# A change to a kernel

A Trainium2 kernel in raw Bass. Each change is traced through the code before it is run; then its result is given, and at the end why.

## The inputs

From the reference program:

~~~python
kernel_name = 'mk_rec_standalone_d1_rec_r8_0d486d'
~~~

The reference program's inputs, by name, type and shape:

~~~text
r_cont_features: float32 [1024, 20]
r_item_id: int32 [1024]
r_past_interactions: int32 [1024, 10]
r_price_rank: int32 [1024]
r_city: int32 [1024]
r_last_item: int32 [1024]
r_impression_index: int32 [1024]
r_past_interactions_sess: int32 [1024, 30]
r_past_actions_sess: int32 [1024, 30]
r_last_click_item: int32 [1024]
r_last_click_impression: int32 [1024]
r_last_interact_index: int32 [1024]
r_neighbor_prices: float32 [1024, 25]
r_city_platform: int32 [1024]
L0_rec_mask: bool [1024, 10]
L0_rec_emb_item: float32 [62500, 128]
L0_rec_emb_price: float32 [30, 128]
L0_rec_emb_city: float32 [6250, 128]
L0_rec_emb_imp: float32 [30, 128]
L0_rec_emb_act: float32 [10, 128]
L0_rec_emb_cp: float32 [7500, 128]
L0_rec_gru_wih0: float32 [2, 192, 256]
L0_rec_gru_whh0: float32 [2, 192, 64]
L0_rec_gru_bih0: float32 [2, 192]
L0_rec_gru_bhh0: float32 [2, 192]
L0_rec_gru_wih1: float32 [2, 192, 128]
L0_rec_gru_whh1: float32 [2, 192, 64]
L0_rec_gru_bih1: float32 [2, 192]
L0_rec_gru_bhh1: float32 [2, 192]
L0_rec_bn_g: float32 [1920]
L0_rec_bn_b: float32 [1920]
L0_rec_w1: float32 [1852, 1920]
L0_rec_b1: float32 [1852]
L0_rec_w2: float32 [256, 1920]
L0_rec_b2: float32 [256]
L0_rec_wout: float32 [256]
L0_rec_bout: float32 []
~~~

## The kernel

This version passes the check below. Parts that the changes do not touch are left out, as marked.

~~~python
from contextlib import ExitStack
import concourse.bass as bass
from concourse import mybir
ALU = mybir.AluOpType
ACT = mybir.ActivationFunctionType
F32 = mybir.dt.float32
F32R = mybir.dt.float32r
BF16 = mybir.dt.bfloat16
I32 = mybir.dt.int32
U32 = mybir.dt.uint32
P = 128
H = 64
T = 30
B = 1024
BT = B // P
C = 2
CW = B // C
PAIRS = T // 2
PEEL = 3
NPAST = 10
FT = 15
MT = 15
H1 = 1852
N2 = 256
EPS = 1e-5
V_ITEM, V_CITY, V_CP, V_PRICE, V_IMP, V_ACT = 62500, 6250, 7500, 30, 30, 10
SMALL = T + 4
G_ITEM, G_LAST, G_LCI, G_CITY, G_CP, G_POOL = range(6)
# ... lines 29 to 31 left out
N_CONT, N_NEIGH = 20, 25
def rec_kernel(nc, d, out):
    xT_dram = nc.dram_tensor("session_x_T", (T, P, B), F32, kind="Internal").ap()
    h0_dram = nc.dram_tensor("layer0_h_T", (T, P, B), F32, kind="Internal").ap()
    small_dram = nc.dram_tensor("small_ids", (SMALL, B), BF16, kind="Internal").ap()
    ctx = ExitStack()
    with ctx:
        def sb(name, shape, dt=F32):
            return ctx.enter_context(nc.sbuf_tensor(name, shape, dt))
        def sem(name):
            return ctx.enter_context(nc.semaphore(name))
# ... lines 43 to 47 left out
        wx = [sb(f"wx{l}", [P, 2, 3, H]) for l in range(2)]
        wa = sb("wa", [P, 2, 3, H])
        wh = [sb(f"wh{l}", [P, 3, 2 * H]) for l in range(2)]
        bih = sb("bih", [P, 2, 3])
        bhh = sb("bhh", [P, 2, 3])
        brz = sb("brz", [P, 2, 3])
        act_T = sb("act_T", [P, V_ACT])
        act_tab = sb("act_tab", [64, 3, 2 * H], BF16)
        emb_s = sb("emb_s", [30, 2, P])
        emb_tab = sb("emb_tab", [90, 2, P], BF16)
        bn1 = sb("bn1", [P, 2, FT])
        bn2 = sb("bn2", [P, 2, MT + 1])
        b1 = sb("b1", [P, MT])
        b2 = sb("b2", [P, 2])
        wout = sb("wout", [P, 2])
        bout = sb("bout", [1, 1])
        prime = sb("prime", [1, 12])
        NCOL = T + NPAST + 5
        ids = sb("ids", [P, NCOL * BT], I32)
        ids_ok = sb("ids_ok", [P, NCOL * BT], I32)
        ids_now = sb("ids_now", [P, 2, 2 * BT], I32)
        other = sb("other", [P, B])
        mv1 = sb("mv1", [P, FT, 2])
# ... lines 71 to 79 left out
        with nc.sbuf_tensor("XH", [P, FT, B], F32) as XH:
            pass
        x_lo = sb("x_lo", [P, FT, B], F32R)
        with ExitStack() as gru:
            def gb(name, shape, dt=F32):
                return gru.enter_context(nc.sbuf_tensor(name, shape, dt))
            h = gb("h", [P, C, CW])
            r = gb("r", [P, C, CW])
            z = gb("z", [P, C, CW])
            n = gb("n", [P, C, CW])
            onehot = gb("onehot", [64, 2, B], BF16)
            act_rows = gb("act_rows", [64, 2, B], BF16)
            E = gb("E", [P, 6, BT, P])
            work = gb("work", [P, 14 * B])
        x_hi = sb("x_hi", [P, FT, B], F32R)
        h1 = sb("h1", [P, 2, B])
        w_hi = sb("w_hi", [P, 2, FT, P], F32R)
        w_lo = sb("w_lo", [P, 2, FT, P], F32R)
        xs = work[:, 0:4 * B].rearrange("p (par f b) -> p par f b", par=2, f=2)
        xe = work[:, 4 * B:8 * B].rearrange("p (par f b) -> p par f b", par=2, f=2)
        ring = work[:, 8 * B:12 * B].rearrange("p (par f t e) -> p par f t e", par=2, f=2, t=BT)
        t_buf = work[:, 12 * B:13 * B].rearrange("p (c b) -> p c b", c=C)
        zh = work[:, 13 * B:14 * B].rearrange("p (c b) -> p c b", c=C)
        small_i = w1r[0:SMALL, 0, 0:8, :].rearrange("p a b -> p (a b)").bitcast(I32)
        small_f = XH[0:SMALL, 0, :]
        small_g = XH[0:SMALL, 1, :]
        small_b = XH[0:SMALL, 2, 0:B // 2].bitcast(BF16)
        ids_neg = XH[:, 3, 0:NCOL * BT]
        part_rest = XH[0:V_ACT, 4, 0:2 * 6 * H].rearrange("p (k n) -> p k n", k=2)
        part = XH[0:V_ACT, 5, 0:3 * 6 * H // 2].bitcast(BF16).rearrange("p (k n) -> p k n", k=3)
        emb_rest = XH[0:30, 9, 0:2 * 2 * P].rearrange("p (k e n) -> p k e n", k=2, e=2)
        emb_part = XH[0:30, 10, 0:3 * P].bitcast(BF16).rearrange("p (k e n) -> p k e n", k=3, e=2)
        feat_rows = XH[0:90, 6:8, :].rearrange("p a b -> p (a b)").bitcast(BF16).rearrange("p (k b) -> p k b", k=4)
        feat_oh = XH[0:90, 12:14, :].rearrange("p a b -> p (a b)").bitcast(BF16).rearrange("p (k b) -> p k b", k=4)
# ... lines 114 to 118 left out
        ps = ctx.enter_context(nc.psum_tensor("ps", [P, 8, CW], F32))
        ps_r, ps_z, ps_xn = ps[:, 0:2, :], ps[:, 2:4, :], ps[:, 4:6, :]
        ps_hn, ps_t = ps[:, 6, :], ps[:, 7, :]
# ... lines 122 to 125 left out
        s_dve = sem("dve_setup")
# ... lines 127 to 130 left out
        s_fgath = sem("features_gathered")
        s_fring = sem("past_column_gathered")
        s_fpool = sem("past_column_pooled")
# ... lines 134 to 140 left out
        s_px = sem("input_products_done")
        s_pr, s_phn, s_pz = sem("r_product"), sem("hn_product"), sem("z_product")
        s_r, s_z, s_n = sem("r_gate"), sem("z_gate"), sem("n_gate")
        s_t1, s_t2, s_zh, s_zc, s_m, s_h = (sem("r_times_hn"), sem("n_argument"), sem("z_times_h"),
                                            sem("banks_free"), sem("n_part"), sem("h_new"))
        s_hs = [sem(f"h_stored{c}") for c in range(C)]
        s_max = sem("session_max")
        s_ft, s_fe = sem("feature_product"), sem("feature_evacuated")
        s_frow = sem("feature_rows_loaded")
        s_foh = sem("feature_onehots")
        s_fx = sem("feature_vector_ops")
        s_sq = sem("feature_square")
        s_sqp = sem("feature_square_summed")
# ... lines 154 to 175 left out
        N_W = 19
        L1N = 2 * T
        def col(j):
            return ids_ok[:, j * BT:(j + 1) * BT]
        block = ctx.enter_context(nc.Block())
        @block.sync
        def _(sp):
# ... lines 183 to 185 left out
            for dst, src in ((ident[:], d["ident"]), (cmp_act[:], d["cmp_act"]), (cmp_emb[:], d["cmp_emb"]),
# ... lines 187 to 190 left out
                sp.dma_start(dst, src).then_inc(s_pre_w, 16)
            sp.wait_ge(s_dve, 1)
            for l in range(2):
                for f in range(2):
                    sp.dma_start(wh[l][f * H:(f + 1) * H, :, f * H:(f + 1) * H], d[f"whh{l}"][f]).then_inc(s_pre_w, 16)
            sp.wait_ge(s_idok, 4)
            sp.dma_start(small_dram, small_b).then_inc(s_small, 16)
            sp.wait_ge(s_tabps, 2)
            for k in range(3):
                for f in range(2):
                    sp.dma_start(act_tab[32 * f + 10 * k:32 * f + 10 * k + 10, :, f * H:(f + 1) * H],
                                 part[:, k, :].rearrange("p (f g n) -> p f g n", f=2, g=3)[:, f]).then_inc(s_parts, 16)
                sp.dma_start(emb_tab[30 * k:30 * k + 30, :, :], emb_part[:, k, :, :]).then_inc(s_parts, 16)
            def load_x(S, par):
                sp.dma_start(xs[:, par, 0, :], xT_dram[S]).then_inc(s_xs[par], 16)
                sp.dma_start(xs[:, par, 1, :], xT_dram[T - 1 - S]).then_inc(s_xs[par], 16)
            def load_actions(S, par):
                sp.dma_start(act_rows[0:32, par, :], small_dram[S].partition_broadcast(32)).then_inc(s_ar[par], 16)
                sp.dma_start(act_rows[32:64, par, :], small_dram[T - 1 - S].partition_broadcast(32)).then_inc(s_ar[par], 16)
            def load1(S, par):
                sp.dma_start(xs[:, par, 0, :], h0_dram[S]).then_inc(s_xs[par], 16)
                sp.dma_start(xs[:, par, 1, :], h0_dram[T - 1 - S]).then_inc(s_xs[par], 16)
            def store_h(S):
                for c in range(C):
                    sp.wait_ge(s_h, 2 * S + c + 3)
                    sp.dma_start(h0_dram[S, 0:H, c * CW:(c + 1) * CW], h[0:H, c, :]).then_inc(s_hs[c], 16)
                    sp.dma_start(h0_dram[T - 1 - S, H:P, c * CW:(c + 1) * CW], h[H:P, c, :]).then_inc(s_hs[c], 16)
            sp.wait_ge(s_small, 16)
            load_actions(0, 0)
            sp.wait_ge(s_xd[0], 33)
            load_x(0, 0)
            with sp.Fori(0, (T // 2 - PEEL) // 2) as i:
                for u in range(2):
                    S = i * 2 + u
                    sp.wait_ge(s_px, S * 2 + 2)
                    sp.sem_inc(s_tick_sp, 1)
                    sp.wait_ge(s_oh, S + 1)
                    load_actions(S + 1, (u + 1) % 2)
                    store_h(S)
                    sp.wait_ge(s_xd[(u + 1) % 2], (i + (u + 1) // 2) * 32 + 33)
                    load_x(S + 1, (u + 1) % 2)
            sp.wait_ge(s_xd[0], 32 * 8 + 1)
            sp.wait_ge(s_xd[1], 32 * 7 + 1)
            with sp.Fori((T // 2 - PEEL) // 2, T // 2 - 1) as i:
                for u in range(2):
                    S = i * 2 + u
                    sp.wait_ge(s_px, S * 2 + 2)
                    sp.sem_inc(s_tick_sp, 1)
                    sp.wait_ge(s_oh, S + 1)
                    load_actions(S + 1, (u + 1) % 2)
                    load_x(S + 1, (u + 1) % 2)
                    store_h(S)
            sp.wait_ge(s_px, 2 * (T - 2) + 2)
            sp.wait_ge(s_oh, T - 1)
# ... lines 245 to 252 left out
            with sp.Fori(0, T // 2 - 1) as i:
                for u in range(2):
                    S = i * 2 + u
# ... lines 256 to 286 left out
        def _(pool):
            pool.wait_ge(s_idok, 3)
            def gather(dst, idx, table, done):
                pool.indirect_dma_start(dst, None, table,
                                        bass.IndirectOffsetOnAxis(ap=idx.bitcast(U32), axis=0)).then_inc(done, 16)
            def gather_pair(j, par, first=False):
                nc.gpsimd.tensor_copy(ids_now[:, par, :], ids_ok[:, bass.ds(j * (2 * BT), 2 * BT)]).then_inc(s_now, 1)
                pool.wait_ge(s_now, j + 1)
                pool.sem_inc(s_tick_pool, 1)
                for f in range(2):
                    for b in range(BT):
                        gather(ring[:, par, f, b, :], ids_now[:, par, f * BT + b:f * BT + b + 1], d["emb_item"],
                               s_gath[par])
            gather_pair(0, 0)
            gather_pair(1, 1)
            with pool.Fori(1, PAIRS // 2) as i:
                for u in range(2):
                    j = i * 2 + u
                    pool.wait_ge(s_t, (j - 1) * 4)
                    gather_pair(j, u)
            pool.wait_ge(s_t, (PAIRS - 2) * 4)
            gather_pair(PAIRS - 1, 0)
            at = T + NPAST
            for slot, table in ((G_ITEM, "emb_item"), (G_LAST, "emb_item"), (G_LCI, "emb_item"),
                                (G_CITY, "emb_city"), (G_CP, "emb_cp")):
                for b in range(BT):
                    gather(E[:, slot, b, :], col(at + slot)[:, b:b + 1], d[table], s_fgath)
            for b in range(BT):
                gather(E[:, G_POOL, b, :], col(T)[:, b:b + 1], d["emb_item"], s_fring)
            pool.wait_ge(s_t, PAIRS * 4)
            with pool.Fori(1, NPAST) as k:
                pool.wait_ge(s_fpool, k)
                nc.gpsimd.tensor_copy(ids_now[:, 1, 0:BT], ids_ok[:, bass.ds((k + T) * BT, BT)]).then_inc(s_fnow, 1)
                pool.wait_ge(s_fnow, k)
                pool.sem_inc(s_tick_pool, 1)
                for b in range(BT):
                    gather(ring[:, 1, 0, b, :], ids_now[:, 1, b:b + 1], d["emb_item"], s_fring)
        @block.tensor
        def _(pe):
            pe.wait_ge(s_pre_w, 16 * N_W)
            pe.wait_ge(s_dve, 5)
            nc.tensor.matmul(ps_hn[0:V_ACT, 0:384], act_T[:], wa[:].rearrange("p f g n -> p (f g n)"),
                             start=True, stop=True).then_inc(s_tabps, 1)
            def transpose_quarter(q, par, w_gath, w_ev):
                if q == 0:
                    pe.wait_ge(s_gath[par], w_gath)
                pe.wait_ge(s_ev, w_ev)
                f, half = q // 2, q % 2
                for k in range(4):
                    last = nc.tensor.transpose(ps_t[:, k * P:(k + 1) * P], ring[:, par, f, 4 * half + k, :], ident[:])
                last.then_inc(s_t, 1)
            def x_product(l, c, par, N):
                pe.wait_ge(s_zc, N + 1)
                for g, bank in enumerate((ps_r, ps_z, ps_xn)):
                    for f in range(2):
                        last = nc.tensor.matmul(bank[f * H:(f + 1) * H, c, :], wx[l][:, f, g, :],
                                                xs[:, par, f, c * CW:(c + 1) * CW], start=True,
                                                stop=(l == 1 and g == 2), skip_group_check=True)
                if l == 0:
                    for g, bank in enumerate((ps_r, ps_z, ps_xn)):
                        last = nc.tensor.matmul(bank[:, c, :], act_tab[:, g, :],
                                                onehot[:, par, c * CW:(c + 1) * CW], start=False, stop=(g == 2),
                                                skip_group_check=True)
                last.then_inc(s_px, 1)
            def h_product(l, c, N):
                pe.wait_ge(s_h, N + 1 + 2 * l)
                nc.tensor.matmul(ps_r[:, c, :], wh[l][:, 0, :], h[:, c, :], start=False, stop=True,
                                 skip_group_check=True).then_inc(s_pr, 1)
                pe.wait_ge(s_t1, N + 1)
                nc.tensor.matmul(ps_hn, wh[l][:, 2, :], h[:, c, :], start=True, stop=True).then_inc(s_phn, 1)
                nc.tensor.matmul(ps_z[:, c, :], wh[l][:, 1, :], h[:, c, :], start=False, stop=True,
                                 skip_group_check=True).then_inc(s_pz, 1)
            for j in range(PEEL):
                for q in range(4):
                    transpose_quarter(q, j % 2, 256 * (j // 2 + 1), 4 * j + q + 1)
            pe.wait_ge(s_parts, 16 * 9)
            with pe.Fori(0, (T // 2 - PEEL) // 2) as i:
                for u in range(2):
                    S = i * 2 + u
                    j, jp = S + PEEL, (u + PEEL) % 2
                    wg = (i + (u + PEEL) // 2 + 1) * 256
                    pe.wait_ge(s_xs[u], (i + 1) * 32)
                    pe.wait_ge(s_oh, S + 1)
# ... lines 370 to 377 left out
            with pe.Fori((T // 2 - PEEL) // 2, T // 2) as i:
                for u in range(2):
                    S = i * 2 + u
# ... lines 381 to 385 left out
            with pe.Fori(T // 2, T) as i:
                for u in range(2):
                    S = i * 2 + u
                    pe.wait_ge(s_xs[u], (i + 1) * 32)
                    for c in range(C):
                        x_product(1, c, u, S * 2 + c)
                        h_product(1, c, S * 2 + c)
            pe.wait_ge(s_fgath, 16 * BT * 5)
            pe.wait_ge(s_fpool, NPAST)
            pe.wait_ge(s_max, 2 * T + 2)
            for k, (slot, x) in enumerate(FEATURES):
# ... lines 397 to 421 left out
            def dense1(m, par, w_m1e):
                pe.wait_ge(s_lo, m + 1)
                pe.wait_ge(s_m1e, w_m1e)
                for half in range(2):
# ... lines 426 to 434 left out
                    last.then_inc(s_m1, 1)
            def dense2(w_norm, slot, w_w2, rhs, start=False, stop=False):
                pe.wait_ge(s_norm, w_norm)
                pe.wait_ge(s_w2[slot], w_w2)
                for m2 in range(2):
                    for half in range(2):
                        last = nc.tensor.matmul(ps[:, 2 * m2 + half, :], w2r[:, slot, m2 * P:(m2 + 1) * P],
                                                rhs[:, half * CW:(half + 1) * CW], start=start, stop=stop,
                                                skip_group_check=True)
                last.then_inc(s_m2, 1)
# ... lines 445 to 459 left out
        def _(act):
            act.wait_ge(s_pre_w, 16 * N_W)
            act.wait_ge(s_dve, 5)
            def evacuate(j, q, par):
                act.wait_ge(s_t, j * 4 + q + 1)
                nc.scalar.activation(xe[:, par, q // 2, (q % 2) * CW:(q % 2 + 1) * CW], ps_t, ACT.Copy).then_inc(s_ev, 1)
            def store_pair(j, par):
                act.wait_ge(s_ev, j * 4 + 5)
                act.dma_start(xT_dram[j], xe[:, par, 0, :]).then_inc(s_xd[par], 16)
                act.dma_start(xT_dram[T - 1 - j], xe[:, par, 1, :]).then_inc(s_xd[par], 16)
            def gates(l, c, N):
                act.wait_ge(s_pr, N + 1)
                nc.scalar.activation(r[:, c, :], ps_r[:, c, :], ACT.Sigmoid, bias=brz[:, l, 0:1]).then_inc(s_r, 1)
                act.wait_ge(s_pz, N + 1)
                nc.scalar.activation(z[:, c, :], ps_z[:, c, :], ACT.Sigmoid, bias=brz[:, l, 1:2]).then_inc(s_z, 1)
            def new(l, c, N):
                act.wait_ge(s_t2, N + 1)
                nc.scalar.activation(n[:, c, :], t_buf[:, c, :], ACT.Tanh, bias=bih[:, l, 2:3]).then_inc(s_n, 1)
            for j in range(PEEL):
                if j >= 2:
                    act.wait_ge(s_xd[j % 2], 32 * (j // 2) + 1)
                for q in range(4):
                    evacuate(j, q, j % 2)
                store_pair(j, j % 2)
            with act.Fori(0, (T // 2 - PEEL) // 2) as i:
                for u in range(2):
                    S = i * 2 + u
                    j, jp = S + PEEL, (u + PEEL) % 2
                    act.wait_ge(s_xd[jp], (i + (u + PEEL) // 2) * 32 + 1)
                    evacuate(j, 0, jp)
                    gates(0, 0, S * 2)
                    evacuate(j, 1, jp)
                    new(0, 0, S * 2)
                    evacuate(j, 2, jp)
                    gates(0, 1, S * 2 + 1)
                    evacuate(j, 3, jp)
                    store_pair(j, jp)
                    new(0, 1, S * 2 + 1)
            for l, first, end in ((0, (T // 2 - PEEL) // 2, T // 2), (1, T // 2, T)):
                with act.Fori(first, end) as i:
                    for u in range(2):
                        for c in range(C):
                            gates(l, c, i * 4 + 2 * u + c)
                            new(l, c, i * 4 + 2 * u + c)
            for k, (slot, x) in enumerate(FEATURES):
                act.wait_ge(s_ft, k + 1)
                bk = 2 * (k % 4)
                nc.scalar.activation(XH[:, x, :], ps[:, bk:bk + 2, :].rearrange("p a b -> p (a b)"), ACT.Copy)\
                    .then_inc(s_fe, 1)
            act.wait_ge(s_fe, 10)
            for k in range(6):
                if k:
                    act.wait_ge(s_sqp, k)
                nc.scalar.activation(sq, XH[:, k, :], ACT.Square).then_inc(s_sq, 1)
            act.wait_ge(s_oth, 64)
            nc.scalar.activation(other[R_CONT2:R_CONT2 + N_CONT, :], other[R_CONT:R_CONT + N_CONT, :], ACT.Square)\
# ... lines 516 to 520 left out
            def split_hi(m, par, w_w1, w_m1):
                act.wait_ge(s_w1[par], w_w1)
                if w_m1 is not None:
                    act.wait_ge(s_m1, w_m1)
                nc.scalar.activation(w_hi[:, par], w1r[:, par], ACT.Copy).then_inc(s_hi, 1)
            split_hi(0, 0, 16, None)
            for k in range(FT):
                nc.scalar.activation(XH[:, k, :], XH[:, k, :], ACT.Identity, bias=std[:, k:k + 1],
                                     scale=ac[:, 0, k:k + 1]).then_inc(s_xhi, 1)
                act.wait_ge(s_xhi, 2 * k + 1)
                nc.scalar.activation(x_hi[:, k, :], XH[:, k, :], ACT.Copy).then_inc(s_xhi, 1)
            split_hi(1, 1, 16, None)
            def deviation(par, w_bn):
                act.wait_ge(s_bn, w_bn)
                nc.scalar.activation(fold2[:, par, 0:1], fold2[:, par, 0:1], ACT.Sqrt).then_inc(s_dev, 1)
            def relu1(m, par):
                act.wait_ge(s_m2, m)
                for half in range(2):
                    act.wait_ge(s_m1, m * 2 + half + 1)
                    act.sem_inc(s_tick_act, 1)
                    nc.scalar.activation(h1[:, par, half * CW:(half + 1) * CW], ps[:, 4 + 2 * par + half, :], ACT.Relu,
                                         bias=b1[:, bass.ds(m, 1)]).then_inc(s_m1e, 1)
                deviation(par, m * 7 + 10)
            deviation(0, 3)
# ... lines 545 to 551 left out
            for m in range(2):
                for half in range(2):
                    nc.scalar.activation(h2[:, m, half * CW:(half + 1) * CW], ps[:, 2 * m + half, :], ACT.Relu,
                                         bias=b2[:, m:m + 1]).then_inc(s_m2e, 1)
            act.wait_ge(s_y, 1)
            nc.scalar.activation(y, ps[0:1, 4:6, :].rearrange("p a b -> p (a b)"), ACT.Sigmoid, bias=bout[:])\
                .then_inc(s_ye, 1)
        @block.vector
        def _(dve):
            V = nc.vector
            for l in range(2):
                last = V.memset(wh[l][:], 0.0)
            last.then_inc(s_dve, 1)
            V.memset(act_tab[:], 0.0)
            V.memset(ones[:], 1.0)
            V.memset(h[:], 0.0).then_inc(s_h, 2)
            V.memset(prime[:, 0:1], 0.0).then_inc(s_zc, 2)
            V.memset(prime[:, 1:2], 0.0).then_inc(s_t1, 1)
            V.memset(prime[:, 2:3], 0.0).then_inc(s_ev, 1)
            for c in range(C):
                V.memset(prime[:, 6 + c:7 + c], 0.0).then_inc(s_hs[c], 1)
                V.memset(prime[:, 10 + c:11 + c], 0.0).then_inc(s_m1e, 1)
                V.memset(prime[:, 8 + c:9 + c], 0.0).then_inc(s_xd[c], 1)
            V.memset(prime[:, 5:6], 0.0).then_inc(s_fpool, 1)
            V.memset(prime[:, 3:4], 0.0).then_inc(s_px, 2)
            V.memset(XH[:, X_SESS, :], -3.0e38).then_inc(s_max, 2)
            dve.wait_ge(s_ids, 48)
            n_item = (T + NPAST + 3) * BT
            ranges = ((0, n_item, V_ITEM), (n_item, n_item + BT, V_CITY), (n_item + BT, n_item + 2 * BT, V_CP))
            for a, b, v in ranges:
                last = V.tensor_scalar(ids_neg[:, a:b], ids[:, a:b], 0.0, float(v), ALU.is_lt, ALU.mult)
            V.tensor_scalar(small_f, small_i, 0.0, small_lim[:, 0:1], ALU.is_lt, ALU.mult).then_inc(s_idok, 1)
            dve.wait_ge(s_idok, 1)
            V.tensor_tensor(ids_neg, ids[:], ids_neg, ALU.add)
            V.tensor_tensor(small_g, small_i, small_f, ALU.add).then_inc(s_idok, 1)
            dve.wait_ge(s_idok, 2)
            for a, b, v in ranges:
                last = V.tensor_scalar(ids_ok[:, a:b], ids_neg[:, a:b], 0.0, float(v - 1), ALU.max, ALU.min)
            last.then_inc(s_idok, 1)
            V.tensor_scalar(small_b, small_g, 0.0, small_lim[:, 1:2], ALU.max, ALU.min).then_inc(s_idok, 1)
            dve.wait_ge(s_pre_w, 16 * N_W)
            V.tensor_tensor(brz[:], bih[:], bhh[:], ALU.add).then_inc(s_dve, 4)
            dve.wait_ge(s_tabps, 1)
            count = [5]
            def link(ins):
                ins.then_inc(s_dve, 1)
                count[0] += 1
                dve.wait_ge(s_dve, count[0])
            for parts, rest, src in ((part, part_rest, ps_hn[0:V_ACT, 0:384]), (emb_part, emb_rest, emb_s[:])):
                link(V.tensor_copy(parts[:, 0], src))
                link(V.tensor_tensor(rest[:, 0], src, parts[:, 0], ALU.subtract))
                link(V.tensor_copy(parts[:, 1], rest[:, 0]))
                link(V.tensor_tensor(rest[:, 1], rest[:, 0], parts[:, 1], ALU.subtract))
                link(V.tensor_copy(parts[:, 2], rest[:, 1]))
            V.memset(prime[:, 4:5], 0.0).then_inc(s_tabps, 1)
            def build_onehot(S, par, w_rows):
                dve.wait_ge(s_ar[par], w_rows)
                dve.wait_ge(s_px, S * 2)
                V.tensor_scalar(onehot[:, par, :], act_rows[:, par, :], cmp_act[:], None, ALU.is_equal).then_inc(s_oh, 1)
            def cell(l, c, N, w_store):
                dve.wait_ge(s_r, N + 1)
                dve.wait_ge(s_phn, N + 1)
                V.scalar_tensor_tensor(t_buf[:, c, :], ps_hn, bhh[:, l, 2:3], r[:, c, :], ALU.add, ALU.mult)\
                    .then_inc(s_t1, 1)
                dve.wait_ge(s_t1, N + 2)
                V.tensor_tensor(t_buf[:, c, :], t_buf[:, c, :], ps_xn[:, c, :], ALU.add).then_inc(s_t2, 1)
                dve.wait_ge(s_z, N + 1)
                V.tensor_tensor(zh[:, c, :], z[:, c, :], h[:, c, :], ALU.mult).then_inc(s_zh, 1)
                dve.wait_ge(s_zh, N + 1)
                V.tensor_scalar(z[:, c, :], z[:, c, :], -1.0, 1.0, ALU.mult, ALU.add).then_inc(s_zc, 1)
                dve.wait_ge(s_zc, N + 3)
                dve.wait_ge(s_n, N + 1)
                V.tensor_tensor(n[:, c, :], n[:, c, :], z[:, c, :], ALU.mult).then_inc(s_m, 1)
                dve.wait_ge(s_m, N + 1)
                if w_store is not None:
                    dve.wait_ge(s_hs[c], w_store)
                V.tensor_tensor(h[:, c, :], n[:, c, :], zh[:, c, :], ALU.add).then_inc(s_h, 1)
            build_onehot(0, 0, 32)
            with dve.Fori(0, T // 2 - 1) as i:
                for u in range(2):
                    S = i * 2 + u
                    cell(0, 0, S * 2, S * 32 + 1)
                    build_onehot(S + 1, (u + 1) % 2, (i + (u + 1) // 2 + 1) * 32)
                    cell(0, 1, S * 2 + 1, S * 32 + 1)
            cell(0, 0, 2 * (T - 2), 32 * (T - 2) + 1)
            build_onehot(T - 1, 1, 32 * (T // 2))
            cell(0, 1, 2 * (T - 2) + 1, 32 * (T - 2) + 1)
            for c in range(C):
                cell(0, c, 2 * (T - 1) + c, 32 * (T - 1) + 1)
            for c in range(C):
                dve.wait_ge(s_hs[c], 32 * T + 1)
            V.memset(h[:], 0.0).then_inc(s_h, 2)
            def cell_max(c, N):
                cell(1, c, N, None)
                dve.wait_ge(s_h, N + 5)
                dve.wait_ge(s_max, N - (2 * T - 2))
                V.tensor_tensor(XH[:, X_SESS, c * CW:(c + 1) * CW], XH[:, X_SESS, c * CW:(c + 1) * CW],
                                h[:, c, :], ALU.max).then_inc(s_max, 1)
            with dve.Fori(T // 2, T // 2 + NPAST - 1) as i:
                for u in range(2):
                    for c in range(C):
                        cell_max(c, i * 4 + 2 * u + c)
                dve.wait_ge(s_fring, (i - (T // 2 - 2)) * (16 * BT))
                dve.wait_ge(s_fpool, i - (T // 2 - 1))
                V.tensor_tensor(E[:, G_POOL], E[:, G_POOL], ring[:, 1, 0], ALU.max).then_inc(s_fpool, 1)
            with dve.Fori(T // 2 + NPAST - 1, T) as i:
                for u in range(2):
                    for c in range(C):
                        cell_max(c, i * 4 + 2 * u + c)
            V.memset(other[:], 0.0).then_inc(s_c2, 1)
            dve.wait_ge(s_frow, 64)
            V.tensor_scalar(feat_oh[:, :, :], feat_rows[:, :, :], cmp_emb[:], None, ALU.is_equal).then_inc(s_foh, 1)
            dve.wait_ge(s_fe, 10)
            dve.wait_ge(s_foh, 1)
            for o, a, b in ((X_INTER, X_ITEM, X_POOL), (X_ILAST, X_ITEM, X_LAST), (X_ILC, X_ITEM, X_LCI),
                            (X_IMPL, X_IMP, X_LII)):
                last = V.tensor_tensor(XH[:, o, :], XH[:, a, :], XH[:, b, :], ALU.mult)
            last.then_inc(s_fx, 1)
            dve.wait_ge(s_sqp, 6)
            V.tensor_copy(s_sb, ps[0:1, 0:2, :].rearrange("p a b -> p (a b)"))
            V.tensor_copy(srow[:, 1, :], ps[0:1, 2:4, :].rearrange("p a b -> p (a b)")).then_inc(s_sum, 1)
            dve.wait_ge(s_sum, 1)
            V.tensor_tensor(srow[:, 0, :], s_sb, s_sb, ALU.mult).then_inc(s_fx, 1)
            dve.wait_ge(s_fx, 2)
            V.tensor_tensor(srow[:, 2, :], srow[:, 0, :], srow[:, 1, :], ALU.subtract).then_inc(s_fx, 1)
            dve.wait_ge(s_fx, 3)
            V.tensor_scalar(srow[:, 2, :], srow[:, 2, :], 0.5, None, ALU.mult).then_inc(s_sum, 1)
            def stats(src, k):
                for half in range(2):
                    last = V.bn_stats(st[:, k, half, :], src[:, half * CW:(half + 1) * CW])
                return last
            def fold(mv, bn, count, w):
                V.tensor_scalar(tmp[:, 0:count], mv[:, 0:count, 1], EPS, None, ALU.add).then_inc(s_fx, 1)
                dve.wait_ge(s_sqrt, 1 if w == 6 else 2)
                V.reciprocal(std[:, 0:count], tmp[:, 0:count]).then_inc(s_fx, 1)
                dve.wait_ge(s_fx, w + 1)
                V.tensor_tensor(ac[:, 0, 0:count], std[:, 0:count], bn[:, 0, 0:count], ALU.mult).then_inc(s_fx, 1)
                dve.wait_ge(s_fx, w + 2)
                V.tensor_tensor(ac[:, 1, 0:count], ac[:, 0, 0:count], mv[:, 0:count, 0], ALU.mult).then_inc(s_fx, 1)
                dve.wait_ge(s_fx, w + 3)
                V.tensor_tensor(std[:, 0:count], bn[:, 1, 0:count], ac[:, 1, 0:count], ALU.subtract).then_inc(s_fx, 1)
            for k in range(FT):
                last = stats(XH[:, k, :], k)
# ... lines 695 to 701 left out
            def split_lo(m, par, w_m1):
                if w_m1 is not None:
                    dve.wait_ge(s_m1, w_m1)
                dve.wait_ge(s_hi, m + 1)
                V.tensor_tensor(w_lo[:, par], w1r[:, par], w_hi[:, par], ALU.subtract).then_inc(s_lo, 1)
            def normalise(par, m, src, col, at):
                for half in range(2):
                    if m is not None:
                        dve.wait_ge(s_m1e, m * 2 + half + 3)
                    last = V.bn_stats(st2[:, par, half, :], src[:, half * CW:(half + 1) * CW])
                last.then_inc(s_bn, 1)
                dve.wait_ge(s_bn, at + 1)
                dve.sem_inc(s_tick_dve, 1)
                V.bn_aggr(mv2[:, par, :], st2[:, par].rearrange("p a b -> p (a b)")).then_inc(s_bn, 1)
                dve.wait_ge(s_bn, at + 2)
                V.tensor_scalar(fold2[:, par, 0:1], mv2[:, par, 1:2], EPS, None, ALU.add).then_inc(s_bn, 1)
                dve.wait_ge(s_dev, 1 if m is None else m + 2)
                V.reciprocal(fold2[:, par, 1:2], fold2[:, par, 0:1]).then_inc(s_bn, 1)
                dve.wait_ge(s_bn, at + 4)
                V.tensor_tensor(fold2[:, par, 2:3], fold2[:, par, 1:2], bn2[:, 0, col], ALU.mult).then_inc(s_bn, 1)
                dve.wait_ge(s_bn, at + 5)
                V.tensor_tensor(fold2[:, par, 3:4], fold2[:, par, 2:3], mv2[:, par, 0:1], ALU.mult).then_inc(s_bn, 1)
                dve.wait_ge(s_bn, at + 6)
                V.tensor_tensor(fold2[:, par, 4:5], bn2[:, 1, col], fold2[:, par, 3:4], ALU.subtract).then_inc(s_bn, 1)
                dve.wait_ge(s_bn, at + 7)
                V.tensor_scalar(src, src, fold2[:, par, 2:3], fold2[:, par, 4:5], ALU.mult, ALU.add).then_inc(s_norm, 1)
            dve.wait_ge(s_oth2, 48)
            split_lo(0, 0, None)
            for k in range(FT):
                dve.wait_ge(s_xhi, 2 * k + 2)
                V.tensor_tensor(x_lo[:, k, :], XH[:, k, :], x_hi[:, k, :], ALU.subtract).then_inc(s_app, 1)
            split_lo(1, 1, None)
            dve.wait_ge(s_c2, 2)
# ... lines 735 to 741 left out
FEATURES = ((G_ITEM, X_ITEM), (G_POOL, X_POOL), (G_LAST, X_LAST), (G_LCI, X_LCI), (G_CITY, X_CITY), (G_CP, X_CP),
            (0, X_PRICE), (1, X_IMP), (1, X_LCIMP), (1, X_LII))
def kernel(**a):
# ... lines 745 to 749 left out
    def w(name):
        return v["L0_rec_" + name]
    def tiles(x):
        x = x.reshape(B, -1)
        return x.reshape(BT, P, -1).transpose(1, 2, 0)
# ... lines 755 to 763 left out
    def wih(x):
        return x.transpose(2, 0, 1).reshape(x.shape[2], 2, 3, H)
    def gates(x0, x1):
        return np.stack([x.reshape(2, 3, H).transpose(0, 2, 1).reshape(P, 3) for x in (x0, x1)], axis=1)
    def other(x, axis):
        x = np.moveaxis(x, axis, 0)
        res = np.zeros((MT * P + P,) + x.shape[1:], x.dtype)
        res[0:H1] = x[N_CONT:N_CONT + H1]
        o = MT * P
        e = N_CONT + H1
        res[o + R_CONT:o + R_CONT + N_CONT] = x[0:N_CONT]
        for k, dst in enumerate((R_SUM2, R_SQ, R_SECOND)):
            res[o + dst] = x[e + k]
        res[o + R_CONT2:o + R_CONT2 + N_CONT] = x[e + 3:e + 3 + N_CONT]
        res[o + R_NEIGH:o + R_NEIGH + N_NEIGH] = x[e + 3 + N_CONT:]
        return res
# ... lines 780 to 815 left out
    aps = {k: nc.dram_tensor("in_" + k, x.shape, mybir.dt.from_np(x.dtype), kind="ExternalInput").ap()
           for k, x in arrays.items()}
    out = nc.dram_tensor("out", (1, B), F32, kind="ExternalOutput").ap()
# ... lines 819 to 822 left out
~~~

## The check

Each version is built for the chip and then run in the instruction-level simulator with its race detector on. The run must end, and the outputs must be finite and agree with the reference within bounds. A version can fail by a data race, a semaphore race, a deadlock, NaN or inf, wrong values, a read of memory that it has not written, or a refusal by the build. The simulator fills memory that was never written with NaN and refuses most reads of bytes that still belong to an earlier tile. The race detector takes semaphore waits and drains, with what follows from them, as order. Queue order serves between TensorE's matmuls and transposes, except in the row-tile case below; on another engine it does not order a compute instruction's write after an earlier compute instruction's read, whatever the distance. It also counts as data races, when nothing orders them, two engines on one PSUM bank and 32-partition quadrant, reads included; two matmuls from different row tiles of one tiling mode into one bank and quadrant; and two Pool instructions in which different Q7 cores both read or both write the same 16 partitions, the cores being counted from each operand's start partition. A wait on an engine's compute instruction covers its earlier compute instructions. Most reads of SBUF or PSUM bytes last written under another tensor's name are refused, padding included.

## Change 1, to the kernel above

~~~diff
--- before.py
+++ after.py
@@ -51,6 +51,7 @@
         bih = sb("bih", [P, 2, 3])
         bhh = sb("bhh", [P, 2, 3])
         brz = sb("brz", [P, 2, 3])
+        brz_neg = sb("brz_neg", [P, 2, 3])
         act_T = sb("act_T", [P, V_ACT])
         act_tab = sb("act_tab", [64, 3, 2 * H], BF16)
         emb_s = sb("emb_s", [30, 2, P])
@@ -61,7 +62,7 @@
         b2 = sb("b2", [P, 2])
         wout = sb("wout", [P, 2])
         bout = sb("bout", [1, 1])
-        prime = sb("prime", [1, 12])
+        prime = sb("prime", [1, 16])
         NCOL = T + NPAST + 5
         ids = sb("ids", [P, NCOL * BT], I32)
         ids_ok = sb("ids_ok", [P, NCOL * BT], I32)
@@ -84,9 +85,10 @@
             def gb(name, shape, dt=F32):
                 return gru.enter_context(nc.sbuf_tensor(name, shape, dt))
             h = gb("h", [P, C, CW])
-            r = gb("r", [P, C, CW])
-            z = gb("z", [P, C, CW])
-            n = gb("n", [P, C, CW])
+            h_hi = gb("h_hi", [P, C, CW], F32R)
+            h_lo = gb("h_lo", [P, C, CW], F32R)
+            wh_hi = gb("wh_hi", [P, 2, 3, 2 * H], F32R)
+            wh_lo = gb("wh_lo", [P, 2, 3, 2 * H], F32R)
             onehot = gb("onehot", [64, 2, B], BF16)
             act_rows = gb("act_rows", [64, 2, B], BF16)
             E = gb("E", [P, 6, BT, P])
@@ -95,6 +97,7 @@
         h1 = sb("h1", [P, 2, B])
         w_hi = sb("w_hi", [P, 2, FT, P], F32R)
         w_lo = sb("w_lo", [P, 2, FT, P], F32R)
+        r, z, n, zc = (XH[:, k, :].rearrange("p (c b) -> p c b", c=C) for k in (9, 10, 11, 14))
         xs = work[:, 0:4 * B].rearrange("p (par f b) -> p par f b", par=2, f=2)
         xe = work[:, 4 * B:8 * B].rearrange("p (par f b) -> p par f b", par=2, f=2)
         ring = work[:, 8 * B:12 * B].rearrange("p (par f t e) -> p par f t e", par=2, f=2, t=BT)
@@ -144,6 +147,7 @@
         s_t1, s_t2, s_zh, s_zc, s_m, s_h = (sem("r_times_hn"), sem("n_argument"), sem("z_times_h"),
                                             sem("banks_free"), sem("n_part"), sem("h_new"))
         s_hs = [sem(f"h_stored{c}") for c in range(C)]
+        s_hhi, s_hlo, s_wsp = sem("h_high_part"), sem("h_low_part"), sem("recurrent_weights_split")
         s_max = sem("session_max")
         s_ft, s_fe = sem("feature_product"), sem("feature_evacuated")
         s_frow = sem("feature_rows_loaded")
@@ -226,9 +230,9 @@
                     sp.sem_inc(s_tick_sp, 1)
                     sp.wait_ge(s_oh, S + 1)
                     load_actions(S + 1, (u + 1) % 2)
-                    store_h(S)
                     sp.wait_ge(s_xd[(u + 1) % 2], (i + (u + 1) // 2) * 32 + 33)
                     load_x(S + 1, (u + 1) % 2)
+                    store_h(S)
             sp.wait_ge(s_xd[0], 32 * 8 + 1)
             sp.wait_ge(s_xd[1], 32 * 7 + 1)
             with sp.Fori((T // 2 - PEEL) // 2, T // 2 - 1) as i:
@@ -306,11 +310,6 @@
                     gather_pair(j, u)
             pool.wait_ge(s_t, (PAIRS - 2) * 4)
             gather_pair(PAIRS - 1, 0)
-            at = T + NPAST
-            for slot, table in ((G_ITEM, "emb_item"), (G_LAST, "emb_item"), (G_LCI, "emb_item"),
-                                (G_CITY, "emb_city"), (G_CP, "emb_cp")):
-                for b in range(BT):
-                    gather(E[:, slot, b, :], col(at + slot)[:, b:b + 1], d[table], s_fgath)
             for b in range(BT):
                 gather(E[:, G_POOL, b, :], col(T)[:, b:b + 1], d["emb_item"], s_fring)
             pool.wait_ge(s_t, PAIRS * 4)
@@ -321,6 +320,17 @@
                 pool.sem_inc(s_tick_pool, 1)
                 for b in range(BT):
                     gather(ring[:, 1, 0, b, :], ids_now[:, 1, b:b + 1], d["emb_item"], s_fring)
+            at = T + NPAST
+            for slot, table in ((G_ITEM, "emb_item"), (G_LAST, "emb_item"), (G_LCI, "emb_item"),
+                                (G_CITY, "emb_city"), (G_CP, "emb_cp")):
+                for b in range(BT):
+                    gather(E[:, slot, b, :], col(at + slot)[:, b:b + 1], d[table], s_fgath)
+            with pool.Fori(T, 2 * T) as S:
+                for c in range(C):
+                    N = S * 2 + c
+                    pool.wait_ge(s_h, N + 3)
+                    pool.wait_ge(s_z, N + 1)
+                    nc.gpsimd.tensor_tensor(zh[:, c, :], z[:, c, :], h[:, c, :], ALU.mult).then_inc(s_zh, 1)
         @block.tensor
         def _(pe):
             pe.wait_ge(s_pre_w, 16 * N_W)
@@ -337,6 +347,7 @@
                 last.then_inc(s_t, 1)
             def x_product(l, c, par, N):
                 pe.wait_ge(s_zc, N + 1)
+                pe.wait_ge(s_t2, N + 1)
                 for g, bank in enumerate((ps_r, ps_z, ps_xn)):
                     for f in range(2):
                         last = nc.tensor.matmul(bank[f * H:(f + 1) * H, c, :], wx[l][:, f, g, :],
@@ -349,17 +360,26 @@
                                                 skip_group_check=True)
                 last.then_inc(s_px, 1)
             def h_product(l, c, N):
-                pe.wait_ge(s_h, N + 1 + 2 * l)
-                nc.tensor.matmul(ps_r[:, c, :], wh[l][:, 0, :], h[:, c, :], start=False, stop=True,
-                                 skip_group_check=True).then_inc(s_pr, 1)
+                def part(w, rhs, g, bank, start=False, stop=False):
+                    return nc.tensor.matmul(bank, w[:, l, g, :], rhs[:, c, :], start=start, stop=stop,
+                                            skip_group_check=True)
+                pe.wait_ge(s_hhi, N + 1 + 2 * l)
+                for w in (wh_lo, wh_hi):
+                    part(w, h_hi, 0, ps_r[:, c, :])
                 pe.wait_ge(s_t1, N + 1)
-                nc.tensor.matmul(ps_hn, wh[l][:, 2, :], h[:, c, :], start=True, stop=True).then_inc(s_phn, 1)
-                nc.tensor.matmul(ps_z[:, c, :], wh[l][:, 1, :], h[:, c, :], start=False, stop=True,
-                                 skip_group_check=True).then_inc(s_pz, 1)
+                part(wh_lo, h_hi, 2, ps_hn, start=True)
+                part(wh_hi, h_hi, 2, ps_hn)
+                pe.wait_ge(s_hlo, N + 1 + 2 * l)
+                part(wh_hi, h_lo, 0, ps_r[:, c, :], stop=True).then_inc(s_pr, 1)
+                part(wh_hi, h_lo, 2, ps_hn, stop=True).then_inc(s_phn, 1)
+                for w in (wh_lo, wh_hi):
+                    part(w, h_hi, 1, ps_z[:, c, :])
+                part(wh_hi, h_lo, 1, ps_z[:, c, :], stop=True).then_inc(s_pz, 1)
             for j in range(PEEL):
                 for q in range(4):
                     transpose_quarter(q, j % 2, 256 * (j // 2 + 1), 4 * j + q + 1)
             pe.wait_ge(s_parts, 16 * 9)
+            pe.wait_ge(s_wsp, 2)
             with pe.Fori(0, (T // 2 - PEEL) // 2) as i:
                 for u in range(2):
                     S = i * 2 + u
@@ -472,9 +492,14 @@
                 nc.scalar.activation(r[:, c, :], ps_r[:, c, :], ACT.Sigmoid, bias=brz[:, l, 0:1]).then_inc(s_r, 1)
                 act.wait_ge(s_pz, N + 1)
                 nc.scalar.activation(z[:, c, :], ps_z[:, c, :], ACT.Sigmoid, bias=brz[:, l, 1:2]).then_inc(s_z, 1)
+                nc.scalar.activation(zc[:, c, :], ps_z[:, c, :], ACT.Sigmoid, bias=brz_neg[:, l, 1:2], scale=-1.0)\
+                    .then_inc(s_zc, 1)
             def new(l, c, N):
-                act.wait_ge(s_t2, N + 1)
+                act.wait_ge(s_t2, N + 3)
                 nc.scalar.activation(n[:, c, :], t_buf[:, c, :], ACT.Tanh, bias=bih[:, l, 2:3]).then_inc(s_n, 1)
+            def high(l, c, N):
+                act.wait_ge(s_h, N + 3 + 2 * l)
+                nc.scalar.activation(h_hi[:, c, :], h[:, c, :], ACT.Copy).then_inc(s_hhi, 1)
             for j in range(PEEL):
                 if j >= 2:
                     act.wait_ge(s_xd[j % 2], 32 * (j // 2) + 1)
@@ -491,16 +516,19 @@
                     evacuate(j, 1, jp)
                     new(0, 0, S * 2)
                     evacuate(j, 2, jp)
+                    high(0, 0, S * 2)
                     gates(0, 1, S * 2 + 1)
                     evacuate(j, 3, jp)
                     store_pair(j, jp)
                     new(0, 1, S * 2 + 1)
+                    high(0, 1, S * 2 + 1)
             for l, first, end in ((0, (T // 2 - PEEL) // 2, T // 2), (1, T // 2, T)):
                 with act.Fori(first, end) as i:
                     for u in range(2):
                         for c in range(C):
                             gates(l, c, i * 4 + 2 * u + c)
                             new(l, c, i * 4 + 2 * u + c)
+                            high(l, c, i * 4 + 2 * u + c)
             for k, (slot, x) in enumerate(FEATURES):
                 act.wait_ge(s_ft, k + 1)
                 bk = 2 * (k % 4)
@@ -565,7 +593,10 @@
             V.memset(act_tab[:], 0.0)
             V.memset(ones[:], 1.0)
             V.memset(h[:], 0.0).then_inc(s_h, 2)
-            V.memset(prime[:, 0:1], 0.0).then_inc(s_zc, 2)
+            V.memset(h_hi[:], 0.0).then_inc(s_hhi, 2)
+            V.memset(h_lo[:], 0.0).then_inc(s_hlo, 2)
+            V.memset(prime[:, 0:1], 0.0).then_inc(s_t2, 2)
+            V.memset(prime[:, 12:13], 0.0).then_inc(s_zc, 2)
             V.memset(prime[:, 1:2], 0.0).then_inc(s_t1, 1)
             V.memset(prime[:, 2:3], 0.0).then_inc(s_ev, 1)
             for c in range(C):
@@ -590,7 +621,16 @@
             last.then_inc(s_idok, 1)
             V.tensor_scalar(small_b, small_g, 0.0, small_lim[:, 1:2], ALU.max, ALU.min).then_inc(s_idok, 1)
             dve.wait_ge(s_pre_w, 16 * N_W)
-            V.tensor_tensor(brz[:], bih[:], bhh[:], ALU.add).then_inc(s_dve, 4)
+            for l in range(2):
+                last = V.tensor_copy(wh_hi[:, l], wh[l][:])
+            last.then_inc(s_wsp, 1)
+            dve.wait_ge(s_wsp, 1)
+            for l in range(2):
+                last = V.tensor_tensor(wh_lo[:, l], wh[l][:], wh_hi[:, l], ALU.subtract)
+            last.then_inc(s_wsp, 1)
+            V.tensor_tensor(brz[:], bih[:], bhh[:], ALU.add).then_inc(s_dve, 2)
+            dve.wait_ge(s_dve, 3)
+            V.tensor_scalar(brz_neg[:], brz[:], -1.0, None, ALU.mult).then_inc(s_dve, 2)
             dve.wait_ge(s_tabps, 1)
             count = [5]
             def link(ins):
@@ -615,10 +655,10 @@
                     .then_inc(s_t1, 1)
                 dve.wait_ge(s_t1, N + 2)
                 V.tensor_tensor(t_buf[:, c, :], t_buf[:, c, :], ps_xn[:, c, :], ALU.add).then_inc(s_t2, 1)
-                dve.wait_ge(s_z, N + 1)
-                V.tensor_tensor(zh[:, c, :], z[:, c, :], h[:, c, :], ALU.mult).then_inc(s_zh, 1)
+                if l == 0:
+                    dve.wait_ge(s_z, N + 1)
+                    V.tensor_tensor(zh[:, c, :], z[:, c, :], h[:, c, :], ALU.mult).then_inc(s_zh, 1)
                 dve.wait_ge(s_zh, N + 1)
-                V.tensor_scalar(z[:, c, :], z[:, c, :], -1.0, 1.0, ALU.mult, ALU.add).then_inc(s_zc, 1)
                 dve.wait_ge(s_zc, N + 3)
                 dve.wait_ge(s_n, N + 1)
                 V.tensor_tensor(n[:, c, :], n[:, c, :], z[:, c, :], ALU.mult).then_inc(s_m, 1)
@@ -626,35 +666,53 @@
                 if w_store is not None:
                     dve.wait_ge(s_hs[c], w_store)
                 V.tensor_tensor(h[:, c, :], n[:, c, :], zh[:, c, :], ALU.add).then_inc(s_h, 1)
+            def low(l, c, N):
+                dve.wait_ge(s_hhi, N + 3 + 2 * l)
+                V.tensor_tensor(h_lo[:, c, :], h[:, c, :], h_hi[:, c, :], ALU.subtract).then_inc(s_hlo, 1)
             build_onehot(0, 0, 32)
-            with dve.Fori(0, T // 2 - 1) as i:
+            def past_max(k):
+                dve.wait_ge(s_fring, (k + 1) * (16 * BT))
+                dve.wait_ge(s_fpool, k)
+                V.tensor_tensor(E[:, G_POOL], E[:, G_POOL], ring[:, 1, 0], ALU.max).then_inc(s_fpool, 1)
+            with dve.Fori(0, T // 2 - NPAST + 1) as i:
                 for u in range(2):
                     S = i * 2 + u
                     cell(0, 0, S * 2, S * 32 + 1)
                     build_onehot(S + 1, (u + 1) % 2, (i + (u + 1) // 2 + 1) * 32)
+                    low(0, 0, S * 2)
                     cell(0, 1, S * 2 + 1, S * 32 + 1)
+                    low(0, 1, S * 2 + 1)
+            with dve.Fori(T // 2 - NPAST + 1, T // 2 - 1) as i:
+                for u in range(2):
+                    S = i * 2 + u
+                    cell(0, 0, S * 2, S * 32 + 1)
+                    build_onehot(S + 1, (u + 1) % 2, (i + (u + 1) // 2 + 1) * 32)
+                    low(0, 0, S * 2)
+                    cell(0, 1, S * 2 + 1, S * 32 + 1)
+                    low(0, 1, S * 2 + 1)
+                past_max(i - (T // 2 - NPAST))
             cell(0, 0, 2 * (T - 2), 32 * (T - 2) + 1)
             build_onehot(T - 1, 1, 32 * (T // 2))
+            low(0, 0, 2 * (T - 2))
             cell(0, 1, 2 * (T - 2) + 1, 32 * (T - 2) + 1)
+            low(0, 1, 2 * (T - 2) + 1)
             for c in range(C):
                 cell(0, c, 2 * (T - 1) + c, 32 * (T - 1) + 1)
+                low(0, c, 2 * (T - 1) + c)
+            past_max(NPAST - 1)
             for c in range(C):
                 dve.wait_ge(s_hs[c], 32 * T + 1)
             V.memset(h[:], 0.0).then_inc(s_h, 2)
+            V.memset(h_hi[:], 0.0).then_inc(s_hhi, 2)
+            V.memset(h_lo[:], 0.0).then_inc(s_hlo, 2)
             def cell_max(c, N):
                 cell(1, c, N, None)
                 dve.wait_ge(s_h, N + 5)
                 dve.wait_ge(s_max, N - (2 * T - 2))
                 V.tensor_tensor(XH[:, X_SESS, c * CW:(c + 1) * CW], XH[:, X_SESS, c * CW:(c + 1) * CW],
                                 h[:, c, :], ALU.max).then_inc(s_max, 1)
-            with dve.Fori(T // 2, T // 2 + NPAST - 1) as i:
-                for u in range(2):
-                    for c in range(C):
-                        cell_max(c, i * 4 + 2 * u + c)
-                dve.wait_ge(s_fring, (i - (T // 2 - 2)) * (16 * BT))
-                dve.wait_ge(s_fpool, i - (T // 2 - 1))
-                V.tensor_tensor(E[:, G_POOL], E[:, G_POOL], ring[:, 1, 0], ALU.max).then_inc(s_fpool, 1)
-            with dve.Fori(T // 2 + NPAST - 1, T) as i:
+                low(1, c, N)
+            with dve.Fori(T // 2, T) as i:
                 for u in range(2):
                     for c in range(C):
                         cell_max(c, i * 4 + 2 * u + c)
~~~

### Trace

1. The hunks in order.
   - `brz_neg` [P,2,3] is new; `prime` widens to 16.
   - In the GRU stack `r`, `z`, `n` go. `h_hi`, `h_lo` (F32R, 4 KiB each) and `wh_hi`, `wh_lo` (3 KiB each) come.
   - `r, z, n, zc` become views of XH slots 9, 10, 11, 14.
   - Semaphores `s_hhi`, `s_hlo`, `s_wsp` are new.
   - SP: `store_h(S)` moves after `load_x`.
   - Pool: the feature gathers move to the end, and a loop computes `zh` for layer 1.
   - PE: `x_product` also waits on `s_t2`. `h_product` uses three F32R products per gate. There is a wait `s_wsp` 2.
   - ACT: `gates` adds `zc` with `s_zc`; `new` waits `N + 3`; `high` is new.
   - DVE: new memsets, weight split and `brz_neg`. `zh` is computed only when `l == 0`, the `1 - z` instruction is removed, and `low` and `past_max` are new. Memsets of `h_hi` and `h_lo` sit between the layers.

2. Space: the stack loses 12 KiB and gains 14 KiB, so growth is about 2 KiB plus 40 bytes. The total includes tensors left out and cannot be formed.

3. Are the split weights written before use? `tensor_copy(wh_hi[:, l], wh[l][:])` follows `s_pre_w` 16*19. `wh_lo` follows `s_wsp` 1, and PE waits `s_wsp` 2. Both matmul operands are F32R. The bias count is 1 + 2 + 2 = 5, with `wait_ge(s_dve, 3)` between producer and reader, so `count = [5]` still agrees.

4. Do the XH views meet setup data? `emb_rest` and `emb_part` use slots 9 and 10. PE waits `s_parts` 144 before any `x_product` or `h_product`, and ACT writes `r` and `z` only after `s_pr` and `s_pz`. That chain closes it. `feat_oh` is 12:14, disjoint from 14. The value of `X_SESS` is not printed.

5. Are the banks freed correctly? `s_zc` starts at 2 and `s_t2` at 2. At N=0 and 1 both waits pass. At N=2 they need 3, which is `zc` and the xn add of N=0. At N=119 they need 120, the increments of N=117. ACT's `s_zc` follows its reads of `ps_r` and `ps_z`, and `s_t2` follows the read of `ps_xn`. `new` at N waits N+3, which is its own add. The primes on DVE precede ACT's increments through `s_dve` 5.

6. Can the recurrence deadlock? `h_product` N=2 needs `s_hhi` 3 and `s_hlo` 3, from `high(0)` and `low(0)`. `build_onehot(1)` before `low(0)` needs `s_px` 2, which is the prime; at S+1=14 it needs 28, products through step 12. No cycle appears. At N=60 both waits need 63: 62 from layer 0, then 64 from the memset. At N=62 `s_hlo` must be 65, from `low(60)`.

7. Are `h_hi` and `h_lo` overwritten early? `high(N)` follows `gates(N)`, which waited `s_pz`, the last PE read. In `cell`, layer 0 waits `s_z` and layer 1 waits `s_zh` behind `s_z`, so `low(N)` follows those reads too. The next `h` write of the same half comes after `s_phn`, hence after `s_hlo` of the previous one.

8. Pool's `zh`: at N=60 it waits `s_h` 63, met only by the memset's step to 64. At N=62 it waits 65, the end of cell 60, which read the old `zh`. At N=119 it waits 122, the end of cell 117. Operands are SBUF, which GpSimd may read. `z` is rewritten only after `high(N)`'s wait on `s_h`, and cell N waited `s_zh`.

9. SP: at S=0 `load_x(1,1)` waits `s_xd[1]` 33, met by pair 1 of the peel. At S=11 `s_xd[0]` must be 5*32 + 32 + 33 = 225 = 32*7 + 1, which is pair 12. ACT stores pair 12 in step 9, so the moved `store_h` causes no cycle.

10. Past columns: `past_max` runs k=1 to 8 for i=6 to 13, then k=9. k=1 needs `s_fring` 256 and `s_fpool` 1. PE issues the last transposes at S=11, so `s_t` reaches 60 in trip i=5, and Pool can fill `ring[:, 1, 0]`. `s_fpool` ends at 10 = NPAST. This closes.

11. The layer switch: `low(0, 1, 59)` reads `h[:, 1]` and `h_hi[:, 1]`, then DVE memsets `h`, `h_hi` and `h_lo`. Between them stand `past_max(9)` and the waits on `s_hs` 961. `s_hs` follows `s_h` 62, which precedes `low`, and no printed wait asks for `s_hlo` 62 there. Such a write after a read on the vector queue stays open for the detector. The Trainium skill's page on VectorE describes a DRAIN after each op but says an op that is not held starts earlier, so it does not close the pair either. This remains a real race suspicion.

12. The cell's arithmetic: before the change, `V.tensor_scalar(z..., -1.0, 1.0, ...)` put 1 - z into `z`, and the next product used it. That line is deleted, and its replacement is written by `nc.scalar.activation(zc[:, c, :], ..., scale=-1.0)`, sigmoid of the negated argument. Who reads `zc`? The product still reads `V.tensor_tensor(n[:, c, :], n[:, c, :], z[:, c, :], ALU.mult)`. No printed line reads `zc`.

13. Numbers: with z = 0.9, n = 0.5, h = 0, the right result is 0.05, and this code gives 0.45. `h = n*z + z*h` replaces `n*(1-z) + z*h` in all 120 cells. Values stay finite. Layer 0's error is stored and feeds layer 1 and the session maximum, so the output moves well beyond rounding.

14. Weighing: the unread `zc` is certain on every schedule and every input, and gives finite wrong values. The pair in step 11 is a single boundary with no printed semaphore, and a race report there could come before the comparison. The forecast puts the wrong gate factor first, with the race as the chief alternative.

Verdict before the run: it gives wrong values (chance of passing: 2 in 100).

### Result

The version was refused by the build.

~~~text
AssertionError: memset: ap has dtype dt.float32r, which MEMSET cannot write (the compiler back end fails NEFF generation with NCC_IXCG864, an ISA check); memset a float32 bitcast of the access pattern instead, ap.bitcast(dt.float32), which fills it with the constant's float32 bits (a float32r matmul truncates the low 12 mantissa bits of whatever the tile holds)
  line 877, in kernel: rec_kernel(nc, aps, out)
  line 587, in rec_kernel: @block.vector
  line 596, in _: V.memset(h_hi[:], 0.0).then_inc(s_hhi, 2)
~~~

## Trying a fix

The message stops at line 596, `V.memset(h_hi[:], 0.0).then_inc(s_hhi, 2)`, inside `@block.vector`: MEMSET cannot write float32r. The change made `h_hi` and `h_lo` F32R for the split products and cleared them under that dtype. The next line, on `h_lo`, and both lines at the layer switch repeat the slip. Each needs the message's float32 bitcast; zero has the same bits, so the F32R matmuls stay. The refusal hides two faults that the trace holds. Step 12's product reads `z`, so it must read `zc`. In step 11 `low(0, 1, 59)` reads `h` and `h_hi` with no wait before their memsets. `s_hlo` stands at 2 + 60 = 62 after it, hence a wait for `2 * T + 2`.

~~~diff
--- before.py
+++ after.py
@@ -594,6 +594,6 @@
             V.memset(ones[:], 1.0)
             V.memset(h[:], 0.0).then_inc(s_h, 2)
-            V.memset(h_hi[:], 0.0).then_inc(s_hhi, 2)
-            V.memset(h_lo[:], 0.0).then_inc(s_hlo, 2)
+            V.memset(h_hi[:].bitcast(F32), 0.0).then_inc(s_hhi, 2)
+            V.memset(h_lo[:].bitcast(F32), 0.0).then_inc(s_hlo, 2)
             V.memset(prime[:, 0:1], 0.0).then_inc(s_t2, 2)
             V.memset(prime[:, 12:13], 0.0).then_inc(s_zc, 2)
@@ -662,5 +662,5 @@
                 dve.wait_ge(s_zc, N + 3)
                 dve.wait_ge(s_n, N + 1)
-                V.tensor_tensor(n[:, c, :], n[:, c, :], z[:, c, :], ALU.mult).then_inc(s_m, 1)
+                V.tensor_tensor(n[:, c, :], n[:, c, :], zc[:, c, :], ALU.mult).then_inc(s_m, 1)
                 dve.wait_ge(s_m, N + 1)
                 if w_store is not None:
@@ -703,7 +703,8 @@
             for c in range(C):
                 dve.wait_ge(s_hs[c], 32 * T + 1)
+            dve.wait_ge(s_hlo, 2 * T + 2)
             V.memset(h[:], 0.0).then_inc(s_h, 2)
-            V.memset(h_hi[:], 0.0).then_inc(s_hhi, 2)
-            V.memset(h_lo[:], 0.0).then_inc(s_hlo, 2)
+            V.memset(h_hi[:].bitcast(F32), 0.0).then_inc(s_hhi, 2)
+            V.memset(h_lo[:].bitcast(F32), 0.0).then_inc(s_hlo, 2)
             def cell_max(c, N):
                 cell(1, c, N, None)
~~~

All four F32R memsets become float32 writes of zero, so the refusal goes. `zc` is complete at the existing wait `s_zc` N + 3, and it restores the factor 1 - z. The new wait asks for 62, which `low`, issued ahead of it, supplies when it completes, so it cannot deadlock. No tensor is added, so space is unchanged. The remaining risk lies in left-out lines: the value of `X_SESS` against slots 11 and 14, and the order of the transposes. A pass is likely. Chance of passing: 80 in 100.

The patched version passed the check.

The pass confirms that the bitcasts clear the refusal, and the patch cures the fault; the patched version was not run on a chip. No run tested the `zc` edit or the wait on `s_hlo` alone. "with no wait before their memsets" is false: `dve.wait_ge(s_hs[c], 32 * T + 1)` stands there, but does not cover `low(0, 1, 59)`. Only the vector queue's running ahead at the layer switch is given up.

## Why change 1 failed

The rule comes from the build's own message: an instruction must be able to write the dtype of its access pattern, and MEMSET cannot write float32r. Before the change, the printed lines wrote tiles declared F32R, such as `x_hi` and `x_lo`, by `activation` and `tensor_tensor`, and none of their memsets wrote through that dtype. The constant is zero, so the truncation of low mantissa bits loses nothing.

On a chip. The build refuses this version, so no program exists and nothing reaches a chip.

The trace in hindsight. Step 6 went by the fault: it counted the memset between the layers as a step of `s_hlo` to 64 without asking whether the instruction is legal for an F32R tile. Step 3 looked at the dtype only for the matmul operands, and step 1 had already noted `h_lo` and `h_hi` as F32R. The earlier kernel's printed lines show no memset of a tile declared F32R; that called for a legality check, though the refusal itself is stated only by the message.

Step 12's finding stands by the arithmetic, and step 11's open pair by the check's rule on a write after a read. The patched version mends both, but no run showed either one, since the build stopped first. Step 14 ranked a numerical fault first, although a build refusal comes before any run.

To carry over. When a change gives a tile the dtype float32r, check every instruction that writes it, the priming memsets included; for a memset the message's cure is a float32 bitcast of the access pattern. Rank a possible build refusal ahead of faults that only a run can show.
